# A change to a kernel

A Trainium2 kernel in Tile. Each change is traced through the code before it is run; then its result is given, and at the end why.

## The inputs

From the reference program:

~~~python
kernel_name = 'mk_xattn_seq_d4_seqx_r4_8806d8'
~~~

The reference program's inputs, by name, type and shape:

~~~text
x: float32 [8, 256, 320]
ctx_768: float32 [8, 120, 192]
L0_xattn_ln1_g: float32 [320]
L0_xattn_ln1_b: float32 [320]
L0_xattn_ln2_g: float32 [320]
L0_xattn_ln2_b: float32 [320]
L0_xattn_ln3_g: float32 [320]
L0_xattn_ln3_b: float32 [320]
L0_xattn_Wq1: float32 [320, 320]
L0_xattn_Wk1: float32 [320, 320]
L0_xattn_Wv1: float32 [320, 320]
L0_xattn_Wo1: float32 [320, 320]
L0_xattn_bo1: float32 [320]
L0_xattn_Wq2: float32 [320, 320]
L0_xattn_Wk2: float32 [192, 320]
L0_xattn_Wv2: float32 [192, 320]
L0_xattn_Wo2: float32 [320, 320]
L0_xattn_bo2: float32 [320]
L0_xattn_Wff1: float32 [320, 2560]
L0_xattn_bff1: float32 [2560]
L0_xattn_Wff2: float32 [1280, 320]
L0_xattn_bff2: float32 [320]
L1_xattn_n1_g: float32 [320]
L1_xattn_n1_b: float32 [320]
L1_xattn_q1: float32 [320, 320]
L1_xattn_k1: float32 [320, 320]
L1_xattn_v1: float32 [320, 320]
L1_xattn_o1_w: float32 [320, 320]
L1_xattn_o1_b: float32 [320]
L1_xattn_n2_g: float32 [320]
L1_xattn_n2_b: float32 [320]
L1_xattn_q2: float32 [320, 320]
L1_xattn_k2: float32 [192, 320]
L1_xattn_v2: float32 [192, 320]
L1_xattn_o2_w: float32 [320, 320]
L1_xattn_o2_b: float32 [320]
L1_xattn_n3_g: float32 [320]
L1_xattn_n3_b: float32 [320]
L1_xattn_ff_w1: float32 [320, 2560]
L1_xattn_ff_b1: float32 [2560]
L1_xattn_ff_w2: float32 [1280, 320]
L1_xattn_ff_b2: float32 [320]
L2_xattn_Wq: float32 [320, 320]
L2_xattn_Wk: float32 [192, 320]
L2_xattn_Wv: float32 [192, 320]
L2_xattn_Wk_ip: float32 [192, 320]
L2_xattn_Wv_ip: float32 [192, 320]
L2_xattn_Wo: float32 [320, 320]
L2_xattn_bo: float32 [320]
L3_xattn_Wq: float32 [320, 320]
L3_xattn_Wk: float32 [192, 320]
L3_xattn_Wv: float32 [192, 320]
L3_xattn_Wq_ca: float32 [4, 320]
L3_xattn_Wk_ca: float32 [192, 320]
L3_xattn_Wv_ca: float32 [192, 320]
L3_xattn_Wout: float32 [320, 320]
L3_xattn_b_out: float32 [320]
~~~

## The kernel

This version passes the check below. Parts that the changes do not touch are left out, as marked.

~~~python
from contextlib import ExitStack
from itertools import islice
import numpy as np
import concourse.bass as bass
import concourse.tile as tile
from concourse import bass_isa, mybir
from concourse._compat import with_exitstack
from concourse.masks import make_identity
F32 = mybir.dt.float32
BF16 = mybir.dt.bfloat16
AF = mybir.ActivationFunctionType
ALU = mybir.AluOpType
AX = mybir.AxisListType
PSUM = bass.MemoryType.PSUM
P = 128
B, N, C = 8, 256, 320
NT = B * N // P
TPB = N // P
M, CC = 120, 192
FF = 4 * C
NF = FF // P
TB = 512
EPS = 1e-5
MAGIC = 12582912.0
CH = [(0, 128), (1, 128), (2, 64)]
CHC = [(0, 128), (1, 64)]
H, D, PAD = 20, 16, 32
G = H * PAD // P
NIP = 16
NTXT = M - NIP
H3, D3, PAD3 = 8, 40, 64
G3 = H3 * PAD3 // P
T3 = 4
K3 = M - T3
Q3 = CC // 2
COL_LN = 0
COL_B1 = 36
COL_ONE = COL_B1 + 40
COL_TXT = COL_ONE + 3
COL_BMK = COL_TXT + 2
NCOL = COL_BMK + 3 * H3 * T3
BIAS = ["L0_xattn_bo1", "L0_xattn_bo2", "L0_xattn_bff2", "L1_xattn_o1_b", "L1_xattn_o2_b",
        "L1_xattn_ff_b2", "L2_xattn_bo", "L3_xattn_b_out"]
class Kernel:
    def __init__(self, ctx, tc, a, out):
        self.ctx, self.tc, self.nc, self.a, self.out = ctx, tc, tc.nc, a, out
        self.persist = ctx.enter_context(tc.tile_pool(name="persist", bufs=1))
        self.small = ctx.enter_context(tc.tile_pool(name="small", bufs=4))
        nc, pool = self.nc, self.persist
        self.x = pool.tile([P, NT, C], F32, name="x_sb")
        self.load_x(0, B)
        self.cols = pool.tile([P, NCOL], F32, name="cols_sb")
        nc.scalar.dma_start(self.cols, a["cols"])
        nc.scalar.dma_start(self.cols[64:, 2:COL_B1:3], a["cols"][:64, 2:COL_B1:3])
        self.ident = pool.tile([P, P], F32, name="ident")
        make_identity(nc, self.ident)
        self.ident16 = pool.tile([P, P], BF16, name="ident16")
        nc.vector.tensor_copy(self.ident16, self.ident)
        self.nhalf = pool.tile([P, TPB], F32, name="nhalf")
# ... lines 60 to 65 left out
    def load_ctx(self):
        src = self.a["ctxT"]
        for dst, s in ((self.ctxT[:, 0], src[:P]), (self.ctxT[:64, 1], src[P:]), (self.ctxT[64:, 1], src[P:])):
            self.nc.sync.dma_start(dst, s)
    def weight(self, pool, tag, name, bufs=1):
        src = self.a[name]
        k, n = src.shape
# ... lines 73 to 80 left out
        src = self.a[name]
# ... lines 82 to 87 left out
    def bias_row(self, pool, i):
        t = pool.tile([P, C], F32, tag="brow", name="brow", bufs=3)
        self.nc.scalar.dma_start(t, self.a["rows"][i : i + 1, :].to_broadcast([P, C]))
        return t
# ... lines 92 to 97 stand in the diff
    def open_flow(self, ctx):
        nc, tc = self.nc, self.tc
        self.ps_f = ctx.enter_context(tc.tile_pool(name="ps_f", bufs=3, space=PSUM))
        self.ps_a = ctx.enter_context(tc.tile_pool(name="ps_a", bufs=2, space=PSUM))
        self.fw = ctx.enter_context(tc.tile_pool(name="f_weights", bufs=1))
        self.fk = fk = ctx.enter_context(tc.tile_pool(name="f_keep", bufs=1))
        self.work = ctx.enter_context(tc.tile_pool(name="f_work", bufs=2))
        self.m32 = fk.tile([P, PAD], F32, name="m32")
        nc.vector.tensor_reduce(self.m32, self.ident.rearrange("p (j r) -> p r j", r=PAD), AX.X, ALU.add)
        self.half = fk.tile([P, 2], F32, name="half")
        nc.vector.tensor_reduce(self.half, self.m32.rearrange("p (s r) -> p s r", s=2), AX.X, ALU.add)
        self.count = 0
    def open_quant(self, pool):
# ... lines 111 to 116 left out
        self.rows = pool.tile([P, 3], F32, name="rows")
        for i in range(3):
            nc.vector.tensor_reduce(self.rows[:, i : i + 1], self.m32[:, 15 + G * i : 30], AX.X, ALU.add)
        nc.vector.tensor_scalar(self.fill, self.rows[:, 0:1], -1e6, 1e6, ALU.mult, ALU.add)
        nc.vector.tensor_scalar(self.rows[:, 1:], self.rows[:, 1:], -1.0, None, ALU.mult)
        self.sel = pool.tile([P, 2, G, P], BF16, name="sel")
        col = pool.tile([P, 2, G], F32, name="selc")
        for i in range(2):
            nc.vector.tensor_reduce(
                col[:, i], self.m32[:, : 15 * (i + 1)].rearrange("p (i g) -> p g i", g=G), AX.X, ALU.add
            )
            nc.vector.tensor_copy(self.sel[:, i], col[:, i].unsqueeze(2).to_broadcast([P, G, P]))
# ... lines 129 to 131 left out
        self.sums = pool.tile([P, B, N], F32, name="sums")
    def open_heads(self, ctx):
        nc = self.nc
        self.hp = fk = ctx.enter_context(self.tc.tile_pool(name="f_heads", bufs=1))
# ... lines 136 to 143 left out
        self.ones_ti = fk.tile([P, PAD], F32, name="ones_ti")
        for i in range(2):
            m = self.cols[:, COL_TXT + i : COL_TXT + i + 1]
# ... lines 147 to 158 stand in the diff
            self.nc.sync.dma_start(
                dst[:, 2 * P :].rearrange("p (h r) -> p h r", r=PAD)[:, :, :D],
                src[:, 2 * P :].rearrange("p (h d) -> p h d", d=D),
            )
        return w
# ... lines 164 to 172 stand in the diff
                dst[:, : 2 * P].rearrange("p (h d) -> p h d", d=D),
                s[:, : 4 * P].rearrange("p (h r) -> p h r", r=PAD)[:, :, :D],
            )
            self.nc.sync.dma_start(dst[:, 2 * P :], s[:, 4 * P :])
        return w
# ... lines 178 to 186 stand in the diff
        return w
    def weight_o(self, tag, name):
        src = self.a[name]
# ... lines 190 to 197 left out
        src = self.a[name]
# ... lines 199 to 203 left out
                    self.nc.sync.dma_start(w[r : r + D, g], src[h * D : (h + 1) * D])
        return w
    def pair(self):
# ... lines 207 to 213 stand in the diff
            return x
        mv = self.small.tile([P, TPB, 2], F32, tag="mv", name="mv")
        for t in range(TPB):
            st = self.small.tile([P, 6], F32, tag="bnst", name="bnst")
            nc.vector.bn_stats(st, x[:, t, :])
            nc.vector.bn_aggr(mv[:, t, :], st)
        ve = self.small.tile([P, TPB], F32, tag="ve", name="ve")
# ... lines 221 to 253 stand in the diff
            nc.scalar.activation(qT[:, s:4:2, :], src, AF.Identity, scale=self.half[:, s : s + 1])
        nc.scalar.copy(qT[:, 4, :], last)
    def put_k(self, kT, src, last, seg=0):
        nc = self.nc
        for s in range(2):
            r = D * (1 - s) + seg
            nc.scalar.activation(
                kT[:, s:4:2], src, AF.Identity, bias=self.m32[:, r : r + 1], scale=self.half[:, s : s + 1]
            )
        nc.scalar.activation(kT[:, 4], last, AF.Identity, bias=self.m32[:, D + seg : D + seg + 1])
    def put_v(self, v, src):
        dst = v.rearrange("p t (h s) c -> p t h s c", s=2)
        sv = src[:, :, : 2 * P].rearrange("p t (h s d) -> p t h s d", s=2, d=D)
        for s in range(2):
            self.nc.scalar.copy(dst[:, :, :8, s, s * D : (s + 1) * D], sv[:, :, :, s, :])
        self.nc.scalar.copy(v[:, :, 16:, :D], src[:, :, 2 * P : C].rearrange("p t (h d) -> p t h d", d=D))
    def max_scores(self, qT, kT, nk, segs, negm):
        nc = self.nc
        per = 512 // (TPB * nk)
        for g0 in range(0, G, per):
            gs = range(g0, min(G, g0 + per))
            s = [self.pair() for _ in range(2)]
            for g in gs:
                for t in range(TPB):
                    for j in range(4):
                        r, o = j * PAD, ((g - g0) * TPB + t) * nk
                        nc.tensor.matmul(
                            s[j // 2][:, j % 2, o : o + nk], qT[r : r + PAD, g, t * P : (t + 1) * P],
                            kT[r : r + PAD, g, :nk], start=True, stop=True,
                        )
            for i in range(2):
                sv = s[i][:, :, : len(gs) * TPB * nk].rearrange("p j (t k) -> p j t k", k=nk)
                for n, (k0, k1) in enumerate(segs):
# ... lines 287 to 305 left out
    def weighted(self, qT, kT, v, kc, ks, text_image, oT):
        nc, scale = self.nc, D ** -0.5
        nk = kc * ks
        per = 2 // kc
# ... lines 310 to 345 left out
        for g in range(G):
# ... lines 347 to 349 left out
            first, end = not shared or g % 2 == 0, not shared or g % 2 == 1
# ... lines 351 to 356 left out
    def project_out_steps(self, b, oT, wo, brow):
        nc = self.nc
        x = self.x[:, TPB * b : TPB * (b + 1), :]
        xb = self.work.tile([P, TPB, C], F32, tag="xb", name="xb", bufs=1)
        nc.gpsimd.tensor_tensor(xb, x, brow.unsqueeze(1).to_broadcast([P, TPB, C]), ALU.add)
        for t in range(TPB):
            yield
            po = self.pair()
            n = oT.shape[1]
            self.mm(po[:, 0, :C], [(oT[:, c, t * P : (t + 1) * P], wo[:, c, :]) for c in range(n)])
            nc.vector.tensor_tensor(x[:, t], po[:, 0, :C], xb[:, t], ALU.add)
    def all_max(self, dst, src):
        nc, n = self.nc, src.shape[1]
        ps = self.bank()
        nc.tensor.transpose(ps[:n, :P], src, self.ident)
        top = self.small.tile([4, 1], F32, tag="top", name="top")
        nc.vector.tensor_reduce(top[:n], ps[:n, :P], AX.X, ALU.max)
        row = self.work.tile([4, P], F32, tag="gl", name="row")
        nc.vector.tensor_copy(row[:n], top[:n].to_broadcast([n, P]))
        ps = self.bank()
        nc.tensor.transpose(ps[:, :n], row[:n], self.ident[:n, :n])
        nc.vector.tensor_copy(dst, ps[:, :n])
# ... lines 379 to 381 left out
    def heads_item(self, b, ln, w, brow, kind):
        nc = self.nc
        it = {}
        def project():
            xT = self.work.tile([P, 3, N], F32, tag="xT", name="xT")
            self.normed_T(b, xT, 0, ln)
            it["q"] = qT = self.hp.tile([P, G, N], F32, tag="qT", name="qT", bufs=3)
            nk = N if kind == "self" else M
            kT = self.hp.tile([P, G * N], F32, tag="kT", name="kT", bufs=3)[:, : G * nk]
            it["k"] = kT = kT.rearrange("p (g k) -> p g k", k=nk)
            it["v"] = v = self.vs[self.count % 3]
            self.count += 1
            if kind != "self":
# ... lines 395 to 421 stand in the diff
        def out():
            both = kind == "both"
            if both:
                oT = self.hp.tile([P, 4, 512], F32, tag="big", name="oT2", bufs=4)
                oT = oT.rearrange("p a n -> p (a n)")[:, : G * N].rearrange("p (g n) -> p g n", n=N)
            else:
                oT = self.work.tile([P, 3, N], F32, tag="oT", name="oT", bufs=1)
# ... lines 429 to 431 left out
        return project, tops, out
    def ff_item(self, blk, ln, which, func, w, brow):
        nc = self.nc
        (w1, w1c), w2 = w
        b1 = COL_B1 + 2 * NF * which
        it = {}
# ... lines 438 to 444 stand in the diff
            hT = [self.hp.tile([P, 4, 512], F32, tag="big", name="hT", bufs=4) for _ in range(3)]
            for i in range(NF):
                s = self.pair()
                for k, col in ((1, (NF + i) * P), (0, i * P)):
                    for c in range(2):
                        nc.tensor.matmul(s[:, k, :], w1[:, c, col : col + P], xT[:, c, :], start=c == 0, stop=False)
                for k in (1, 0):
                    r = 64 * k
                    nc.tensor.matmul(
                        s[:, k, :], w1c[r : r + 64, i * P : (i + 1) * P], xT[r : r + 64, 2, :], start=False, stop=True
                    )
                gl = self.work.tile([P, TB], F32, tag="gl", name="gl")
                nc.scalar.activation(gl, s[:, 1, :], func, bias=self.cols[:, b1 + NF + i : b1 + NF + i + 1])
                nc.vector.scalar_tensor_tensor(
                    hT[i // 4][:, i % 4, :], s[:, 0, :], self.cols[:, b1 + i : b1 + i + 1], gl, ALU.add, ALU.mult
                )
                yield
            for t0 in range(0, TB // P, TPB):
                j = blk * (TB // P) + t0
                x = self.x[:, j : j + TPB, :]
                xb = self.work.tile([P, TPB, C], F32, tag="xb", name="xb", bufs=1)
                nc.gpsimd.tensor_tensor(xb, x, brow.unsqueeze(1).to_broadcast([P, TPB, C]), ALU.add)
                po = self.pair()
                for t in range(TPB):
                    o = (t0 + t) * P
                    self.mm(po[:, t, :C], [(hT[i // 4][:, i % 4, o : o + P], w2[:, i, :]) for i in range(NF)])
                nc.vector.tensor_tensor(x, po[:, :, :C], xb, ALU.add)
                yield
        return lambda: iter(()), project, out
# ... lines 474 to 487 left out
    def run_flow(self, items, before={}, after={}):
# ... lines 489 to 504 left out
    def open_context(self, pool, dram):
# ... lines 506 to 508 left out
        self.kd["last"] = dram.tile([P, B, G3, K3], F32, name="kd_last")
        self.vd["last"] = dram.tile([P, B, H3, PAD3], F32, name="vd_last")
# ... lines 511 to 513 left out
    def context_steps(self):
        nc, pool = self.nc, self.cp
        def weight(tag, name, bufs=1):
# ... lines 517 to 520 left out
            for dst, s in ((w[:, 0], src[:P]), (w[:64, 1], src[P:]), (w[64:, 1], src[P:])):
                if padded:
# ... lines 523 to 526 left out
                    dst, s = dst[:, 2 * P :], s[:, 4 * P :]
# ... lines 528 to 537 left out
        def keys_to(ps, w, cols, b, k0, k1):
            n = b.stop - b.start
            k = k1 - k0
            for o, gs in cols:
                outs = [ps[:, i, o : o + n * k].rearrange("p (b k) -> p b k", b=n) for i in range(len(gs))]
# ... lines 543 to 578 left out
        for b in range(B):
            ps = values(w2, (b, b), M)
            st = self.vst[b % 2].rearrange("p (h d) -> p h d", d=PAD)
            for i in range(2):
                nc.scalar.activation(
                    st[:M, :, i * D : (i + 1) * D], ps[:M, i, :C].rearrange("p (h d) -> p h d", d=D), AF.Identity,
                    scale=self.cols[:M, COL_TXT + i : COL_TXT + i + 1],
# ... lines 586 to 589 left out
        ps = self.pair()
# ... lines 591 to 598 left out
        for b in range(0, B, 2):
            ps = values((w2, w2), (b, b + 1), K3)
            for i in range(2):
                st = self.vst[i][:, : H3 * PAD3].rearrange("p (h d) -> p h d", d=PAD3)
                if b == 0:
                    zero = self.ident[:, :1].unsqueeze(2).to_broadcast([P, H3, PAD3 - D3])
                    nc.scalar.activation(st[:, :, D3:], zero, AF.Identity, scale=0.0)
                nc.scalar.copy(st[:K3, :, :D3], ps[:K3, i, :C].rearrange("p (h d) -> p h d", d=D3))
                nc.sync.dma_start(self.vd["last"][:K3, b + i], st[:K3])
            yield
        for b in range(0, B, 2):
            ps = self.pair()
            keys_to(ps, w, ((0, (0, 1)), (2 * K3, (2, 3))), slice(b, b + 2), 0, K3)
            st = pool.tile([P, 2, G3, K3], F32, tag="ks", name="kst")
            pv = ps[:, :, : 4 * K3].rearrange("p i (g b k) -> p g i b k", g=2, b=2)
            for i in range(2):
                for g in range(2):
                    nc.scalar.activation(
                        st[:, i, 2 * g : 2 * g + 2], pv[:, g, :, i], AF.Identity,
                        bias=self.cols[:, COL_ONE + 2 : COL_ONE + 3],
                    )
                nc.sync.dma_start(self.kd["last"][:, b + i], st[:, i])
            yield
    def weight_rows3(self, pool, tag, name):
        src = self.a[name]
        w = pool.tile([P, 3, H3, PAD3], F32, tag=tag, name=tag)
        self.nc.gpsimd.memset(w, 0.0)
        for h in range(H3):
            r = h * D3
            while r < (h + 1) * D3:
# ... lines 629 to 638 stand in the diff
        src = self.a[name]
        w = pool.tile([P, G3, C], F32, tag=tag, name=tag)
        self.nc.gpsimd.memset(w, 0.0)
        for h in range(H3):
            r = h % 2 * PAD3
            self.nc.sync.dma_start(w[r : r + D3, h // 2, :], src[h * D3 : (h + 1) * D3])
        return w
    def open_last(self, pool, w):
        nc = self.nc
        HT = H3 * T3
# ... lines 649 to 651 left out
        wq_ca = pool.tile([T3, C], F32, name="wq_ca")
        nc.sync.dma_start(wq_ca, self.a["L3_xattn_Wq_ca"])
        wz = w["z"] = pool.tile([P, 3, H3, PAD], F32, name="wz")
        nc.gpsimd.memset(wz, 0.0)
        ones = w["ones"] = pool.tile([P, PAD3], F32, name="ones3")
        nc.gpsimd.memset(ones, 1.0)
        k2, v2T = (self.work.tile([P, 3, B * HT], F32, tag="xh", name=n) for n in ("k2", "v2T"))
        wk2 = w["k2"] = pool.tile([P, 3, B * HT], F32, name="wk2")
        v2W = w["v2"] = pool.tile([P, B * HT // P, C], F32, name="v2W")
        pairs = lambda m: self.cols[:, COL_BMK + m * HT : COL_BMK + (m + 1) * HT]
        def first():
            ps = self.bank()
            for c, n in CH:
                nc.tensor.transpose(ps[:n, c * T3 : (c + 1) * T3], wq_ca[:, c * P : c * P + n], self.ident[:T3, :T3])
            for c, n in CH:
                nc.vector.tensor_tensor(
# ... lines 668 to 673 stand in the diff
                yield
                ps = self.pair()
                for m, rows in CH:
                    o = ps[:rows, m // 2, m % 2 * B * HT : (m % 2 + 1) * B * HT]
                    self.mm(
                        o.rearrange("p (b h t) -> p b h t", h=H3, t=T3),
                        [(wt[:n, c, m * P : m * P + rows], rep[c]) for c, n in CHC],
                    )
                    nc.vector.tensor_tensor(
                        dst[:rows, m].rearrange("p (b k) -> p b k", k=HT), o.rearrange("p (b k) -> p b k", k=HT),
                        pairs(m)[:rows].unsqueeze(1).to_broadcast([rows, B, HT]), ALU.mult,
                    )
        def second():
            ps = self.pair()
            for m, rows in CH:
                o = ps[:rows, m // 2, m % 2 * B * HT : (m % 2 + 1) * B * HT]
                self.mm(o, [(w["wqT"][:n, c, m * P : m * P + rows], k2[:n, c]) for c, n in CH])
                nc.scalar.copy(wk2[:rows, m, :], o)
            yield
            ps = self.pair()
            for i in range(B * HT // P):
                self.mm(ps[:, i, :C], [(v2T[:n, c, i * P : (i + 1) * P], w["wo_rows"][:n, c, :]) for c, n in CH])
            nc.scalar.copy(v2W, ps[:, :, :C])
        return first, second, lambda: iter(())
    def last_item(self, b, w, brow, to):
        nc = self.nc
        HT = H3 * T3
        scale = D3 ** -0.5
        it = {}
# ... lines 703 to 715 stand in the diff
            z = it["z"] = kz[:, 512 : 512 + 2 * N].rearrange("p (g n) -> p g n", n=N)
            vu = self.vs[self.count % 3].rearrange("p t h d -> p (t h d)")
            self.count += 1
            v = it["v"] = vu[:, : H3 * PAD3].rearrange("p (h d) -> p h d", d=PAD3)
            u = it["u"] = vu[:, 512 : 512 + TPB * H3 * PAD].rearrange("p (t h r) -> p t h r", h=H3, r=PAD)
            cs = it["c"] = w["pool"].tile([P, 2, CC], F32, tag="cs", name="cs", bufs=3)
            nc.gpsimd.memset(cs, 0.0)
            for j in range(4):
                nc.sync.dma_start(
                    cs[j * PAD : j * PAD + T3], self.a["ca"][:, b].unsqueeze(1).to_broadcast([T3, 2, CC])
                )
            nc.sync.dma_start(kT, self.kd["last"][:, b])
            nc.sync.dma_start(v[:K3], self.vd["last"][:K3, b])
            bd = self.work.tile([P, 3, 4, HT], F32, tag="xh", name="bd")
            for c, n in CH:
                nh = 4 if c < 2 else 2
                mask = self.cols[:n, COL_BMK + c * HT : COL_BMK + (c + 1) * HT].rearrange("p (h t) -> p h t", t=T3)
                nc.gpsimd.tensor_tensor(
                    bd[:n, c, :nh, :], w["k2"][:n, c, b * HT : (b + 1) * HT].unsqueeze(1).to_broadcast([n, nh, HT]),
                    mask[:, 3 * c : 3 * c + nh, 0].unsqueeze(2).to_broadcast([n, nh, HT]), ALU.mult,
# ... lines 736 to 764 stand in the diff
            negc = self.small.tile([P, 4, 2, 2], F32, tag="negc", name="negc")
            for g0 in range(0, G3, 2):
                s = self.pair()
                for i in range(2):
                    for t in range(TPB):
                        for j in range(2):
                            r, o = j * PAD3, (i * TPB + t) * K3
                            nc.tensor.matmul(
                                s[:, j, o : o + K3], qT[r : r + PAD3, g0 + i, t * P : (t + 1) * P],
                                kT[r : r + PAD3, g0 + i, :], start=True, stop=True,
# ... lines 775 to 780 left out
            for g in range(2):
                s = [self.pair() for _ in range(2)]
# ... lines 783 to 795 left out
            nT = self.work.tile([8, 2 * N], F32, tag="nT", name="nT3", bufs=1)
            ps = self.bank()
# ... lines 798 to 810 left out
        def out():
            qT, kT, z, cs, v, u = (it[n] for n in "qkzcvu")
# ... lines 813 to 840 left out
            oc = self.work.tile([P, 2, CC], F32, tag="xh", name="oc")
# ... lines 842 to 900 left out
            ps = self.bank()
            r = b * HT % P
            p2v = p2.rearrange("p (t h) k -> p t (h k)", t=2)
            self.mm(ps[r : r + HT, :N], [(p2v[:, t, :], w["sel"][:, t, :]) for t in range(2)])
            pT = self.work.tile([P, N], F32, tag="gl", name="pT")
            nc.scalar.copy(pT[r : r + HT], ps[r : r + HT, :N])
            x = self.x[:, TPB * b : TPB * (b + 1), :]
            xb = self.work.tile([P, TPB, C], F32, tag="xb", name="xb", bufs=1)
            nc.gpsimd.tensor_tensor(xb, x, brow.unsqueeze(1).to_broadcast([P, TPB, C]), ALU.add)
            yield
            po = self.pair()
            for t in range(TPB):
                o = slice(t * P, (t + 1) * P)
                terms = [(oT[:, g, o], w["wo"][:, g, :]) for g in range(G3)]
                self.mm(po[:, t, :C], terms + [(pT[r : r + HT, o], w["v2"][r : r + HT, b * HT // P, :])])
                nc.vector.tensor_tensor(x[:, t], po[:, t, :C], xb[:, t], ALU.add)
                nc.sync.dma_start(to[b, o, :], x[:, t])
        return project, tops, out
class Quant:
    def __init__(self, k, pool, kpool, ln, w, brow, cross):
        self.k, self.pool, self.kpool, self.ln, self.w, self.brow, self.cross = k, pool, kpool, ln, w, brow, cross
        self.kc, self.ks = (1, M) if cross else (TPB, P)
        self.nk = self.kc * self.ks
        per = 2 // self.kc
        self.units = [(range(g, min(G, g + per)), h) for g in range(0, G, per) for h in range(2)]
        nc = k.nc
        n = "c" if cross else "s"
        self.am = pool.tile([P, 3, B], F32, name=f"am_{n}")
# ... lines 929 to 936 stand in the diff
        )
    def project_all(self):
        k, nc, w = self.k, self.k.nc, self.w
        x = k.normed(0, self.ln)
        for b in range(B):
            xT = k.work.tile([P, 3, N], F32, tag="xT", name="xT")
            k.turned(x, xT, 0, self.ln)
            if b + 1 < B:
                x = k.normed(b + 1, self.ln)
            q = self.q[b] = self.pool.tile([P, 3 * N], F32, tag="Q", name="Q", bufs=B)
# ... lines 947 to 962 stand in the diff
    def keys_all(self):
        k, nc, w = self.k, self.k.nc, self.w
        for b in range(B):
            kt = self.kk[b] = self.kpool.tile([P, 3 * M], F32, tag="K2", name="K2", bufs=B)
            ps = k.pair()
            for m in range(3):
                k.mm(
# ... lines 970 to 972 left out
            nc.scalar.copy(kt, ps[:, 0, : 3 * M])
            yield
    def values_all(self):
        k, nc, w = self.k, self.k.nc, self.w
        for b in range(B):
            v = self.v[b] = self.kpool.tile([P, 1, C], F32, tag="V2", name="V2", bufs=B)
            ps = k.pair()
            k.mm(ps[:M, 0, :C], [(k.ctxT[:, c, b, :], w["v"][:, c, :]) for c in range(2)])
            nc.scalar.copy(v[:M, 0, :], ps[:M, 0, :C])
            self.top(2, b, v[:M])
            yield
    def queries_all(self):
        k, nc, w = self.k, self.k.nc, self.w
        x, xT = {}, {}
        def norm(b):
            x[b] = k.normed(b, self.ln, on=nc.gpsimd)
        def turn(b):
# ... lines 990 to 1002 stand in the diff
                    todo[r - 5 * b](b)
            yield
    def steps(self):
# ... lines 1006 to 1011 left out
        nc.vector.tensor_scalar(sc[:, 9:10], sc[:, 3:4], sc[:, 4:5], D ** -0.5, ALU.mult, ALU.mult)
        ic = k.small.tile([P, 1], F32, tag="ic", name="ic")
        nc.vector.reciprocal(ic, sc[:, 9:10])
        nc.vector.tensor_scalar(sc[:, 10:11], ic, -1.0, k.rows[:, 0:1], ALU.mult, ALU.mult)
    def step_of(self, i, j):
        nc, sc = self.k.nc, self.sc
        nc.vector.tensor_scalar(sc[:, 3 + i : 3 + j], sc[:, i:j], 1e-8, 1.0 / 127.0, ALU.max, ALU.mult)
        nc.vector.reciprocal(sc[:, 6 + i : 6 + j], sc[:, 3 + i : 3 + j])
    def whole(self, b, fast=False):
# ... lines 1021 to 1023 left out
        tk = k.work.tile([P, 3 * N], F32, tag="xT", name="tk")
        nc.gpsimd.tensor_scalar(tk[:, : 3 * nk], kt, sc[:, 7:8], MAGIC, ALU.mult, ALU.add)
        yield
        tq = k.work.tile([P, 3 * N], F32, tag="xh", name="tq")
        to.tensor_scalar(tq, q, sc[:, 6:7], MAGIC, ALU.mult, ALU.add)
        yield
        kh = self.kk[b] = kt.bitcast(BF16)[:, : 5 * nk].rearrange("p (c n) -> p c n", n=nk)
        to.tensor_scalar(
            kh[:, :3].rearrange("p c n -> p (c n)"), tk[:, : 3 * nk], MAGIC, k.half[:, 0:1], ALU.subtract, ALU.mult
        )
        yield
        to.tensor_scalar(
            kh[:, 3:].rearrange("p c n -> p (c n)"), tk[:, : 2 * nk], MAGIC, k.half[:, 1:2], ALU.subtract, ALU.mult
# ... lines 1037 to 1040 left out
    def whole_v(self, b):
        k, nc, sc, ks, kc = self.k, self.k.nc, self.sc, self.ks, self.kc
        v = self.v[b]
        tv = k.work.tile([P, TPB, C], F32, tag="xh", name="tv")
# ... lines 1045 to 1048 left out
        dst = vh[:ks, :kc].rearrange("p t (h s) c -> p t h s c", s=2)
        src = tv[:ks, :kc, : 2 * P].rearrange("p t (h s d) -> p t h s d", s=2, d=D)
# ... lines 1051 to 1069 left out
    def operands(self, b, g, j):
        r, m = j * PAD, g // 2
        rows = slice(r, r + PAD)
# ... lines 1073 to 1133 left out
        for ps in s:
# ... lines 1135 to 1138 left out
    def sums_all(self):
        k, nc, kc, ks = self.k, self.k.nc, self.kc, self.ks
        st, todo = {}, []
        def add(b, g, c, es, at):
# ... lines 1143 to 1145 left out
            end = g == G - 1 and c == kc - 1
# ... lines 1147 to 1197 left out
    def out_all(self):
# ... lines 1199 to 1202 left out
        def values(b, gs, w):
            for n, g in enumerate(gs):
# ... lines 1205 to 1207 left out
                at = g // 2 % 2 * N
                for c in range(kc):
                    for j in range(4):
                        i = (n * kc + c) * N
                        nc.tensor.matmul(
                            o[j * PAD : (j + 1) * PAD, at : at + N], self.v[b][:ks, c, k.head(g, j), :],
                            w[:ks, j, i : i + N], start=g in (0, 4) and c == 0, stop=g in (3, 4) and c == kc - 1,
                            skip_group_check=True,
                        )
                if g in (3, 4):
# ... lines 1218 to 1220 left out
                    dst = oT[:, :2, :] if g == 3 else oT[:, 2:, :]
# ... lines 1222 to 1232 left out
        def project(b):
            yield from k.project_out_steps(b, st.pop(("oT", b)), self.w["o"], self.brow)
# ... lines 1235 to 1237 left out
        todo, projects = [], {}
# ... lines 1239 to 1261 left out
def kernel_body(ctx: ExitStack, tc: tile.TileContext, a, out):
    k = Kernel(ctx, tc, a, out)
    with ExitStack() as es:
# ... lines 1265 to 1275 left out
        dram = es.enter_context(tc.tile_pool(name="ahead", bufs=1, space=bass.MemoryType.DRAM))
        ff = ExitStack()
        with tc.tile_pool(name="l0", bufs=1) as pool:
            k.open_quant(pool)
            with tc.tile_pool(name="l0_keys", bufs=1, side="right") as kpool:
# ... lines 1281 to 1295 left out
            with tc.tile_pool(name="context", bufs=1, side="right") as cp:
# ... lines 1297 to 1341 left out
        before = {12: load_cross, 24: load_both}
# ... lines 1343 to 1352 left out
def _constants():
    p = np.arange(P)
    one = [p % PAD == D, p % PAD == D + 1, p % PAD3 == D3, p < NTXT, (p >= NTXT) & (p < M)]
# ... lines 1356 to 1358 left out
    cols = np.concatenate([np.stack(one, 1), bmk.reshape(P, -1)], 1).astype(np.float32)
# ... lines 1360 to 1363 left out
def _layout(inputs):
    i = {k: np.asarray(v) for k, v in inputs.items()}
    cols, bmv, sel = _constants()
# ... lines 1367 to 1407 left out
~~~

## The check

Each version is built for the chip and then run in the instruction-level simulator with its race detector on. The run must end, and the outputs must be finite and agree with the reference within bounds. A version can fail by a data race, a semaphore race, a deadlock, NaN or inf, wrong values, a read of memory that it has not written, or a refusal by the build. The simulator fills memory that was never written with NaN and refuses most reads of bytes that still belong to an earlier tile. Tile gives a tile its slot at its first write; tiles of one tag take their slots in the order in which the code first writes them, while other ready work may be reordered; a deadlock over slots is found when the kernel is built.

## Change 1, to the kernel above

~~~diff
--- before.py
+++ after.py
@@ -92,6 +92,21 @@
     def mm(self, out, pairs):
         for i, (l, r) in enumerate(pairs):
             self.nc.tensor.matmul(out, l, r, start=i == 0, stop=i == len(pairs) - 1)
+    def duo(self, outs, terms):
+        n = len(terms[0]) - 1
+        for c in range(n):
+            for o, t in zip(outs, terms):
+                self.nc.tensor.matmul(o, *t[c], start=c == 0, stop=False)
+        for o, t in zip(outs, terms):
+            self.nc.tensor.matmul(o, *t[n], start=False, stop=True)
+    @staticmethod
+    def by_weight(w, x, m, i):
+        s, h = slice(m * P, (m + 1) * P), slice(64 * i, 64 * (i + 1))
+        return [(w[:, c, s], x[:, c, :]) for c in range(2)] + [(w[h, 2, s], x[h, 2, :])]
+    @staticmethod
+    def by_token(w, x, t, i):
+        s, h = slice(t * P, (t + 1) * P), slice(64 * i, 64 * (i + 1))
+        return [(x[:, c, s], w[:, c, :]) for c in range(2)] + [(x[h, 2, s], w[h, 2, :])]
     @staticmethod
     def head(g, j):
         return 8 * (g // 2) + 2 * j + g % 2 if g < G - 1 else 4 * g + j
@@ -147,12 +162,13 @@
             nc.vector.tensor_copy(self.ones_ti[:, i * D : (i + 1) * D], m.to_broadcast([P, D]))
     def rows_of(self, w, src):
         if src.shape[0] == C:
-            return [(w[:, 0], src[:P]), (w[:, 1], src[P : 2 * P]), (w[64:, 2], src[2 * P :])]
+            return [(w[:, 0], src[:P]), (w[:, 1], src[P : 2 * P])] + [(w[i : i + 64, 2], src[2 * P :]) for i in (0, 64)]
         return [(w[:, 0], src[:P]), (w[:64, 1], src[P:])]
     def weight_q(self, tag, name):
         n = -(-self.a[name].shape[0] // P)
         w = self.fw.tile([P, n, 3 * P], F32, tag=tag, name=tag)
-        self.nc.gpsimd.memset(w[:64, 2] if n == 3 else w[64:, 1], 0.0)
+        if n == 2:
+            self.nc.gpsimd.memset(w[64:, 1], 0.0)
         self.nc.gpsimd.memset(w[:, :, 2 * P :], 0.0)
         for dst, src in self.rows_of(w, self.a[name]):
             self.nc.sync.dma_start(dst[:, : 2 * P], src[:, : 2 * P])
@@ -164,9 +180,7 @@
     def weight_k(self, tag, name, pool=None):
         src = self.a[name]
         w = (pool or self.fw).tile([P, -(-src.shape[0] // P), 3 * P], F32, tag=tag, name=tag)
-        if src.shape[0] == C:
-            self.nc.gpsimd.memset(w[:64, 2], 0.0)
-        else:
+        if src.shape[0] == CC:
             self.nc.gpsimd.memset(w[64:, 1], 0.0)
         for dst, s in self.rows_of(w, src):
             self.nc.sync.dma_start(
@@ -178,9 +192,7 @@
     def weight_v(self, tag, name, pool=None):
         src = self.a[name]
         w = (pool or self.fw).tile([P, -(-src.shape[0] // P), C], F32, tag=tag, name=tag)
-        if src.shape[0] == C:
-            self.nc.gpsimd.memset(w[:64, 2], 0.0)
-        else:
+        if src.shape[0] == CC:
             self.nc.gpsimd.memset(w[64:, 1], 0.0)
         for dst, s in self.rows_of(w, src):
             self.nc.sync.dma_start(dst, s)
@@ -207,7 +219,7 @@
         return self.ps_f.tile([P, 2, 512], F32, tag="f", name="pf")
     def bank(self):
         return self.ps_a.tile([P, 512], F32, tag="a", name="pa")
-    def normed(self, b, ln, twice=False, on=None):
+    def normed(self, b, ln, on=None):
         nc = self.nc
         x = self.x[:, TPB * b : TPB * (b + 1), :]
         if ln is None:
@@ -221,33 +233,32 @@
         nc.vector.tensor_scalar(ve, mv[:, :, 1], EPS, None, ALU.add)
         rstd = self.small.tile([P, TPB], F32, tag="rstd", name="rstd")
         nc.gpsimd.tensor_tensor(rstd, ve, self.nhalf, ALU.pow)
-        xh = self.work.tile([P, TPB, 3 * P], F32, tag="xh", name="xh")
+        xh = self.work.tile([P, TPB, C], F32, tag="xh", name="xh")
         for t in range(TPB):
-            for c0, c1, off in ((0, C, 0), (C - 64, C, 64))[: 1 + twice]:
-                (on or nc.vector).tensor_scalar(
-                    xh[:, t, c0 + off : c1 + off], x[:, t, c0:c1], mv[:, t, 0:1], rstd[:, t : t + 1],
-                    ALU.subtract, ALU.mult,
-                )
+            (on or nc.vector).tensor_scalar(
+                xh[:, t], x[:, t], mv[:, t, 0:1], rstd[:, t : t + 1], ALU.subtract, ALU.mult
+            )
         return xh
-    def turned(self, x, dst, at, ln=None, twice=False):
+    def turned(self, x, dst, at, ln=None):
         nc = self.nc
         ps = self.pair()
-        for i, c0 in enumerate((0, P, 2 * P if twice else C - P)):
+        for i, n in CH:
             for t in range(TPB):
                 o = i % 2 * N + t * P
-                nc.tensor.transpose(ps[:, i // 2, o : o + P], x[:, t, c0 : c0 + P], self.ident)
+                nc.tensor.transpose(ps[:n, i // 2, o : o + P], x[:, t, i * P : i * P + n], self.ident)
         if ln is None:
             nc.scalar.copy(dst[:, :2, at : at + N], ps[:, 0, :].rearrange("p (c n) -> p c n", c=2))
-            nc.scalar.copy(dst[:, 2, at : at + N], ps[:, 1, :N])
+            for r in (0, 64):
+                nc.scalar.copy(dst[r : r + 64, 2, at : at + N], ps[:64, 1, :N])
             return
-        for i in range(3):
+        for i, r, n in ((0, 0, P), (1, 0, P), (2, 0, 64), (2, 64, 64)):
             g = COL_LN + 6 * ln + i
             nc.scalar.activation(
-                dst[:, i, at : at + N], ps[:, i // 2, i % 2 * N : (i % 2 + 1) * N], AF.Identity,
-                bias=self.cols[:, g + 3 : g + 4], scale=self.cols[:, g : g + 1],
+                dst[r : r + n, i, at : at + N], ps[:n, i // 2, i % 2 * N : (i % 2 + 1) * N], AF.Identity,
+                bias=self.cols[r : r + n, g + 3 : g + 4], scale=self.cols[r : r + n, g : g + 1],
             )
-    def normed_T(self, b, dst, at, ln=None, twice=False):
-        self.turned(self.normed(b, ln, twice), dst, at, ln, twice)
+    def normed_T(self, b, dst, at, ln=None):
+        self.turned(self.normed(b, ln), dst, at, ln)
     def put_q(self, qT, src, last):
         nc = self.nc
         for s in range(2):
@@ -395,27 +406,24 @@
                 nc.sync.dma_start(kT, self.kd[kind][:, b])
                 nc.sync.dma_start(v[:M, 0], self.vd[kind][:M, b])
             yield
-            chunks = lambda wt, m: [(wt[:, c, m * P : (m + 1) * P], xT[:, c, :]) for c in range(3)]
+            two = lambda wt, m, n: [self.by_weight(wt[i], xT, m[i], i) for i in range(n)]
             if kind == "self":
                 ps = self.pair()
-                for m in range(2):
-                    self.mm(ps[:, m, :N], chunks(w["q"], m))
-                    self.mm(ps[:, m, N:], chunks(w["k"], m))
-                last = self.bank()
-                self.mm(last[:, :N], chunks(w["q"], 2))
-                self.mm(last[:, N:], chunks(w["k"], 2))
-                self.put_q(qT, ps[:, :, :N], last[:, :N])
-                self.put_k(kT, ps[:, :, N:], last[:, N:])
+                for n, o in (("q", 0), ("k", N)):
+                    self.duo([ps[:, m, o : o + N] for m in range(2)], two((w[n], w[n]), (0, 1), 2))
+                last = self.pair()
+                self.duo([last[:, i, :N] for i in range(2)], two((w["q"], w["k"]), (2, 2), 2))
+                self.put_q(qT, ps[:, :, :N], last[:, 0, :N])
+                self.put_k(kT, ps[:, :, N:], last[:, 1, :N])
                 yield
                 ps = self.pair()
-                for t in range(TPB):
-                    self.mm(ps[:, t, :C], [(xT[:, c, t * P : (t + 1) * P], w["v"][:, c, :]) for c in range(3)])
+                self.duo([ps[:, t, :C] for t in range(TPB)], [self.by_token(w["v"], xT, t, t) for t in range(TPB)])
                 self.put_v(v, ps[:, :, :C])
                 return
             ps = self.pair()
-            for m in range(3):
-                self.mm(ps[:, m // 2, m % 2 * N : (m % 2 + 1) * N], chunks(w["q"], m))
-            self.put_q(qT, ps[:, 0, :].rearrange("p (c n) -> p c n", c=2), ps[:, 1, :N])
+            self.duo([ps[:, m, :N] for m in range(2)], two((w["q"], w["q"]), (0, 1), 2))
+            self.duo([ps[:, 0, N:]], two((w["q"],), (2,), 1))
+            self.put_q(qT, ps[:, :, :N], ps[:, 0, N:])
         def tops():
             segs = [(0, N)] if kind == "self" else [(0, M)] if kind == "cross" else [(0, NTXT), (NTXT, M)]
             yield from self.top_scores(it["q"], it["k"], segs[-1][1], segs)
@@ -438,7 +446,7 @@
         def project():
             it["x"] = xT = self.hp.tile([P, 3, TB], F32, tag="qT", name="xTf", bufs=3)
             for i in range(TB // N):
-                self.normed_T(blk * (TB // N) + i, xT, i * N, ln, twice=True)
+                self.normed_T(blk * (TB // N) + i, xT, i * N, ln)
                 yield
         def out():
             xT = it["x"]
@@ -629,10 +637,11 @@
                 c = r // P
                 end = min((h + 1) * D3, (c + 1) * P)
                 s = h * PAD3 + r - h * D3
-                self.nc.sync.dma_start(
-                    w[r - c * P : end - c * P, c, :, :D3],
-                    src[s : s + end - r].rearrange("k (h d) -> k h d", d=D3),
-                )
+                for up in (0, 64)[: 1 + (c == 2)]:
+                    self.nc.sync.dma_start(
+                        w[up + r - c * P : up + end - c * P, c, :, :D3],
+                        src[s : s + end - r].rearrange("k (h d) -> k h d", d=D3),
+                    )
                 r = end
         return w.rearrange("p c h d -> p c (h d)")
     def weight_heads3(self, pool, tag, name):
@@ -668,6 +677,7 @@
                     wz[:n, c, :, :T3], pairs(c)[:n].rearrange("p (h t) -> p h t", t=T3),
                     ps[:n, c * T3 : (c + 1) * T3].unsqueeze(1).to_broadcast([n, H3, T3]), ALU.mult,
                 )
+            nc.scalar.copy(wz[64:, 2], wz[:64, 2])
             yield
             rep = [self.ctxT[:n, c, :, K3:].unsqueeze(2).to_broadcast([n, B, H3, T3]) for c, n in CHC]
             for dst, wt in ((k2, w["wk_ca"]), (v2T, w["wv_ca"])):
@@ -703,13 +713,7 @@
         def project():
             x = self.x[:, TPB * b : TPB * (b + 1), :]
             xT = self.work.tile([P, 3, N], F32, tag="xT", name="xT")
-            ps = self.pair()
-            for c, n in CH:
-                for t in range(TPB):
-                    o = c % 2 * N + t * P
-                    nc.tensor.transpose(ps[:n, c // 2, o : o + P], x[:, t, c * P : c * P + n], self.ident)
-            nc.scalar.copy(xT[:, :2, :], ps[:, 0, :].rearrange("p (c n) -> p c n", c=2))
-            nc.scalar.copy(xT[:64, 2, :], ps[:64, 1, :N])
+            self.turned(x, xT, 0)
             qT = it["q"] = self.hp.tile([P, G3, N], F32, tag="qT", name="qT3", bufs=3)
             kz = self.hp.tile([P, G * N], F32, tag="kT", name="kz", bufs=3)
             kT = it["k"] = kz[:, : G3 * K3].rearrange("p (g k) -> p g k", k=K3)
@@ -736,29 +740,28 @@
                 )
             yield
             ps = self.pair()
-            for g in range(G3):
-                self.mm(
-                    ps[:, g // 2, g % 2 * N : (g % 2 + 1) * N],
-                    [(w["wq"][:n, c, g * P : (g + 1) * P], xT[:n, c, :]) for c, n in CH],
+            for r in range(2):
+                self.duo(
+                    [ps[:, i, r * N : (r + 1) * N] for i in range(2)],
+                    [self.by_weight(w["wq"], xT, 2 * r + i, i) for i in range(2)],
                 )
-            nc.scalar.copy(qT, ps.rearrange("p i (g n) -> p (i g) n", n=N))
+            nc.scalar.copy(
+                qT.rearrange("p (r i) n -> p r i n", i=2), ps.rearrange("p i (r n) -> p r i n", n=N)
+            )
             yield
             ps = self.pair()
             wz = w["z"].rearrange("p c h r -> p c (h r)")
-            for g in range(2):
-                self.mm(ps[:, 0, g * N : (g + 1) * N], [(wz[:n, c, g * P : (g + 1) * P], xT[:n, c, :]) for c, n in CH])
+            self.duo([ps[:, g, :N] for g in range(2)], [self.by_weight(wz, xT, g, g) for g in range(2)])
             for t in range(TPB):
                 for c, n in CH:
-                    o, nh = t * N + 3 * c * HT, 4 if c < 2 else 2
+                    o, nh = N + 3 * c * HT, 4 if c < 2 else 2
                     nc.tensor.matmul(
-                        ps[:, 1, o : o + nh * HT], xT[:n, c, t * P : (t + 1) * P],
-                        bd[:n, c, :nh, :].rearrange("p h r -> p (h r)"), start=t == 0 and c == 0,
-                        stop=t == TPB - 1 and c == 2, skip_group_check=True,
+                        ps[:, t, o : o + nh * HT], xT[:n, c, t * P : (t + 1) * P],
+                        bd[:n, c, :nh, :].rearrange("p h r -> p (h r)"), start=c == 0, stop=c == 2,
+                        skip_group_check=True,
                     )
-            nc.scalar.activation(
-                z, ps[:, 0, :].rearrange("p (g n) -> p g n", n=N), AF.Identity, bias=self.m32[:, T3 : T3 + 1]
-            )
-            nc.scalar.copy(u, ps[:, 1, :].rearrange("p (t h r) -> p t h r", h=H3, r=PAD))
+            nc.scalar.activation(z, ps[:, :, :N], AF.Identity, bias=self.m32[:, T3 : T3 + 1])
+            nc.scalar.copy(u, ps[:, :, N:].rearrange("p t (h r) -> p t h r", r=PAD))
         def tops():
             qT, kT, z, cs = it["q"], it["k"], it["z"], it["c"]
             negm = self.small.tile([P, 2, G3, TPB], F32, tag="negm", name="negm3")
@@ -929,8 +932,6 @@
         nc.gpsimd.memset(self.am, 0.0)
         self.sc = pool.tile([P, 16], F32, name=f"sc_{n}")
         self.q, self.kk, self.v = {}, {}, {}
-    def chunks(self, wt, xT, m):
-        return [(wt[:, c, m * P : (m + 1) * P], xT[:, c, :]) for c in range(3)]
     def top(self, i, b, src):
         self.k.nc.vector.tensor_reduce(
             self.am[: src.shape[0], i, b : b + 1], src, AX.XY if i == 2 else AX.X, ALU.max, apply_absolute_value=True
@@ -947,16 +948,16 @@
             kt = self.kk[b] = self.kpool.tile([P, 3 * N], F32, tag="K", name="K", bufs=B)
             v = self.v[b] = self.kpool.tile([P, TPB, C], F32, tag="V", name="V", bufs=B)
             ps = k.pair()
-            for t in range(TPB):
-                k.mm(ps[:, t, :C], [(xT[:, c, t * P : (t + 1) * P], w["v"][:, c, :]) for c in range(3)])
+            k.duo([ps[:, t, :C] for t in range(TPB)], [k.by_token(w["v"], xT, t, t) for t in range(TPB)])
             nc.scalar.copy(v, ps[:, :, :C])
             qv, kv = (a.rearrange("p (c n) -> p c n", c=3) for a in (q, kt))
-            for dst, n in ((qv, "q"), (kv, "k")):
-                ps = k.pair()
-                for m in range(3):
-                    k.mm(ps[:, m // 2, m % 2 * N : (m % 2 + 1) * N], self.chunks(w[n], xT, m))
-                nc.scalar.copy(dst[:, :2], ps[:, 0, :].rearrange("p (c n) -> p c n", c=2))
-                nc.scalar.copy(dst[:, 2], ps[:, 1, :N])
+            pq, pk = k.pair(), k.pair()
+            for ps, n in ((pq, "q"), (pk, "k")):
+                k.duo([ps[:, m, :N] for m in range(2)], [k.by_weight(w[n], xT, m, m) for m in range(2)])
+            k.duo([pq[:, 0, N:], pk[:, 1, N:]], [k.by_weight(w[n], xT, 2, i) for i, n in enumerate("qk")])
+            for i, (dst, ps) in enumerate(((qv, pq), (kv, pk))):
+                nc.scalar.copy(dst[:, :2], ps[:, :, :N])
+                nc.scalar.copy(dst[:, 2], ps[:, i, N:])
             self.top(2, b, v)
             self.top(0, b, q)
             self.top(1, b, kt)
@@ -990,13 +991,14 @@
             xT[b] = k.work.tile([P, 3, N], F32, tag="xT", name="xT")
             k.turned(x.pop(b), xT[b], 0, self.ln)
             self.q[b] = self.pool.tile([P, 3 * N], F32, tag="Q", name="Q", bufs=B)
-        def project(b, m):
+        def project(b, ms):
             ps = k.pair()
-            k.mm(ps[:, 0, :N], self.chunks(w["q"], xT[b], m))
-            nc.scalar.copy(self.q[b][:, m * N : (m + 1) * N], ps[:, 0, :N])
-            if m == 2:
+            k.duo([ps[:, i, :N] for i in range(len(ms))], [k.by_weight(w["q"], xT[b], m, i) for i, m in enumerate(ms)])
+            dst = self.q[b][:, ms[0] * N : (ms[-1] + 1) * N]
+            nc.scalar.copy(dst.rearrange("p (m n) -> p m n", n=N), ps[:, : len(ms), :N])
+            if len(ms) == 1:
                 self.top(0, b, self.q[b])
-        todo = {0: norm, 2: turn, 3: lambda b: project(b, 0), 6: lambda b: project(b, 1), 7: lambda b: project(b, 2)}
+        todo = {0: norm, 2: turn, 3: lambda b: project(b, (0, 1)), 7: lambda b: project(b, (2,))}
         for r in range(5 * B + 3):
             for b in range(B):
                 if r - 5 * b in todo:
~~~

### Trace

1. Hunks in order.
- `duo`, `by_weight`, `by_token`: interleaved PSUM groups; chunk 2 becomes a K=64 matmul on partitions `64*i:64*(i+1)`.
- `rows_of`, `weight_q/k/v`: rows 256:320 go to both halves of `w[:, 2]`; the memset of `w[:64, 2]` goes.
- `normed`: `twice` removed, `xh` shrinks to `[P, TPB, C]`.
- `turned`: chunk 2 is transposed into `ps[:64, 1]` and copied to both halves of `dst[:, 2]`.
- `heads_item`: `duo` projections; `last` moves from tag "a" to tag "f".
- `ff_item`: drops `twice=True`.
- `weight_rows3`: chunk 2 is loaded at `up` 0 and 64.
- `first`: new `nc.scalar.copy(wz[64:, 2], wz[:64, 2])`.
- `last_item`: uses `turned`; q through `duo`; z in `ps[:, g, :N]`, u in `ps[:, t, N:]`.
- `Quant`: `chunks` removed; `project_all` holds `pq`, `pk`; `queries_all` projects (0,1) then (2,).

2. `duo` and banks. The Trainium skill (PSUM — Partial Sum Buffer) states that a start clears the written-bits of the whole bank on the quadrants written, not the data, and that different row tiles may not write one bank at once. A pair `[P, 2, 512]` F32 is two banks. Do two open groups share a bank? Outputs: `ps[:, 0]`/`ps[:, 1]`, `last[:, 0]`/`last[:, 1]`, `pq[:, 0, N:]`/`pk[:, 1, N:]`. Each is a different bank. Row tiles: bank 0 always gets i=0 (rows 0:64), bank 1 always i=1 (rows 64:128), including `pq` bank 0 with i=0 and `pk` bank 1 with i=1. The single `duo([ps[:, 0, N:]])` uses i=0 in bank 0. The u matmul with c=2 uses rows 0:64 into bank t; for t=1 that is bank 1, where z's last matmul used rows 64:128. Between them stand t=0's three matmuls and t=1's c=0 and c=1 matmuls on all 128 rows. The exposure is small, and no printed semaphore covers it; it stays a possible conflict.

3. Sequential groups in one bank. Self attention: q closes in columns 0:256 with `stop=True`, then k starts in 256:512. The start clears bits only, so q's data remains for `put_q`. The same holds for `pq[:, 0, N:]` and for z before u. No finished group is accumulated again.

4. Weights. `w[:, 2]` is now written on 0:64 and 64:128 with `src[256:]`. In `weight_q` the DMA fills columns 0:256 and the first D of each 32-column head in 256:384; `memset(w[:, :, 2 * P :], 0.0)` covers the gaps on all partitions. `weight_k` fills `dst[:, :256]` and `dst[:, 256:]` for each entry, `weight_v` the whole row. The CC case keeps its memset. Every `w[h, 2, s]` read has a writer. The output weight that meets `oT` chunk 2 is loaded in `weight_o`, which is mostly left out and unchanged.

5. `turned` with `ln`. i=2, n=64: `o = 0 + t*128`, `ps[:64, 1, o:o+128]` from `x[:, t, 256:320]`, inside the 320 columns of `xh`. Reads are `ps[:64, 1, 0:256]`, all written. Scale and bias: g = 6·ln+2 and g+3 both lie in `2:COL_B1:3`. `dma_start(self.cols[64:, 2:COL_B1:3], a["cols"][:64, 2:COL_B1:3])` copies the lower half to the upper, so rows 0:64 and 64:128 hold the same values for features 256:319. The entry (2, 64, 64) reads PSUM partitions 0:64, writes 64:128, with bias and scale at 64:128. Is that shift legal? The Trainium skill does not say for ScalarE; the start-partition check it lists concerns VectorE SBUF inputs. All starts are quadrant starts (0, 64). This stays an open risk of refusal. The values are right because both halves of the columns agree.

6. `ff_item`. It reads `xT[r : r + 64, 2, :]` for r=64 and 0. The old `twice` path put features 256:319 on both halves; the new `turned` does too. Equivalent.

7. `heads_item` layouts. Cross: m=0 goes to `ps[:, 0, :N]`, m=1 to `ps[:, 1, :N]`, m=2 to `ps[:, 0, N:]`; `put_q(qT, ps[:, :, :N], ps[:, 0, N:])` receives [P, 2, N] in order m=0,1. Self: `last[:, 0, :N]` is q chunk 2, `last[:, 1, :N]` is k chunk 2. Two "f" pairs are live of three, both read before the `yield`. The slots suffice.

8. `weight_rows3`. h=6 spans r=240..280: c=1 to 256, then c=2 with rows 0:24 and 64:88. h=7: r=280..320, rows 24:64 and 88:128. The upper half mirrors the lower, within 128. `wz[64:, 2]` is copied after the `tensor_tensor` that writes `wz[:64, 2, :, :T3]`, the rest being memset zeros; the ranges are disjoint and Tile tracks the dependency. Which loader fills `w["wq"]` is left out; `wq[:n, c, g*P:(g+1)*P]` matches the 512 columns of `weight_rows3`.

9. `last_item` q. r=0: g=0 to bank 0 columns 0:256, g=1 to bank 1; r=1: g=2, 3 at 256:512. The copy maps `qT[(r i)]` = g=2r+i to `ps[i, r]`. Consistent.

10. `last_item` u. HT=32. For each t: c=0, o=256, width 128, columns 256:384, start; c=1, o=256+96=352, columns 352:480; c=2, o=256+192=448, width 64, columns 448:512, stop. The start on bank t clears its bits. c=1 adds on 352:384 (head 3, features 120:160 straddle 128) and overwrites 384:480; c=2 adds on 448:480 (head 6) and overwrites 480:512. Each t now owns a bank, and `start=c == 0` is given per t. `ps[:, :, N:]` is 8×32 per t, matching `u`. `bd[:64, 2, :2]` and `xT[:64, 2]` are written. Sound.

11. `project_all`. The v pair is allocated, written and copied; then `pq`, `pk`: at most three slots, and v's release depends only on its own copy. First writes run v, pq, pk in code order; the next `turned` waits on the copy of an earlier pair, which needs nothing later. No cycle appears among printed lines. `dst[:, :2]` takes m=0,1; `dst[:, 2]` takes `pq[:, 0, N:]` and `pk[:, 1, N:]`, the ranges written.

12. `queries_all`. ms=(0,1): dst is columns 0:512 of Q as [P,2,N] from `ps[:, :2, :N]`. ms=(2,): columns 512:768 from `ps[:, :1, :N]`, then `top`. Last trip b=7: r=35+7=42, inside `range(43)`. `xT` has two slots: turn(b) at 5b+2, last read at 5b+7, turn(b+2) at 5b+12. Tag "xh" keeps size 3·N from `tq`, so space does not grow.

13. Weighing. No unwritten read, wrong index or slot cycle was found. Two possibilities remain: a refusal of the shifted activation of step 5, and the row-tile meeting in bank 1 of step 2, separated by full-height matmuls. The riskiest new access is `xT[64:128, 2]` against `w[64:128, 2]`; it is closed by the `(2, 64, 64)` entry or the `for r in (0, 64)` copies in `turned`, and by the `for i in (0, 64)` in `rows_of`, the `up` loop in `weight_rows3` and the `wz` copy. The version is forecast to pass.

Verdict before the run: it passes the check (chance of passing: 72 in 100).

### Result

The version failed with a data race.

~~~text
PsumBankConflict: PSUM bank conflict (core 0): PE WRITE(pf_14800) and the earlier PE WRITE(pf_14800) both use PSUM bank 5, partitions 0-31, and nothing orders them: the earlier instruction is PE instruction #11740 and engine PE is only synchronized with PE instructions through #11718. PSUM collision: two Tensor Engine matmuls from different row tiles (stationary operands at SBUF partitions 64 and 0, tiling mode 64x128) write the same PSUM bank quadrant (partitions 0-127 and 0-127) without ordering. The PE array runs different row tiles of one tiling mode concurrently; on trn2 this is NRT error 1004 (PSUM_COLLISION) at 4 or more fp32 columns per matmul and silently wrong sums at 1-2 columns.
Prior Instruction I-14806 :  PE Matmult out=[dt.float32@pf_14800_set+512:[[1024, 128], [1, 256]]] in=[dt.float32@xT_14688_set+49664:[[768, 64], [1, 256]], dt.float32@wz_13286_set+49792:[[768, 64], [1, 128]]] start_tensor_calc=False stop_tensor_calc=True tile_size=(64, 128) tile_position=(64, 0) 
Current Instruction I-14812 :  PE Matmult out=[dt.float32@pf_14800_set+960:[[1024, 128], [1, 64]]] in=[dt.float32@bd_14709_set+256:[[384, 64], [1, 64]], dt.float32@xT_14688_set+640:[[768, 64], [1, 128]]] start_tensor_calc=False stop_tensor_calc=True tile_size=(64, 128) tile_position=(0, 0)  update:S[PE_49]+=12
~~~

## Trying a fix

Step 2 names this meeting. Prior I-14806 is z, g=1 (`wz`, offset 512, rows 64:128); current I-14812 is u, t=1, c=2 (offset 960 = 512 + 448, rows 0:64). Bank 1 needs one row tile, hence `bd` rows 64:128 filled.

~~~diff
--- before.py
+++ after.py
@@ -741,4 +741,5 @@
             yield
             ps = self.pair()
+            nc.scalar.copy(bd[64:, 2, :2], bd[:64, 2, :2])
             for r in range(2):
                 self.duo(
@@ -756,7 +757,8 @@
                 for c, n in CH:
                     o, nh = N + 3 * c * HT, 4 if c < 2 else 2
+                    r = 64 * t if c == 2 else 0
                     nc.tensor.matmul(
-                        ps[:, t, o : o + nh * HT], xT[:n, c, t * P : (t + 1) * P],
-                        bd[:n, c, :nh, :].rearrange("p h r -> p (h r)"), start=c == 0, stop=c == 2,
+                        ps[:, t, o : o + nh * HT], xT[r : r + n, c, t * P : (t + 1) * P],
+                        bd[r : r + n, c, :nh, :].rearrange("p h r -> p (h r)"), start=c == 0, stop=c == 2,
                         skip_group_check=True,
                     )
~~~

In this pair every K=64 matmul into bank 0 now uses rows 0:64 and every one into bank 1 rows 64:128. `turned` fills both halves of `xT[:, 2]`, and the new copy fills the upper half of `bd`, inside the existing tile. The copy shifts partitions as the `wz` copy does and adds one ScalarE access to a slot of tag "xh". A later fault in left-out lines is the main remaining risk. Chance of passing: 87 in 100.

The patched version passed the check.

The pass confirms that the unordered meeting of row tiles in bank 1 was the fault and that the `bd` copy builds; the patched version was not run on a chip. The patch cures the fault by keeping bank t on row tile t and adds no wait between TensorE writes. All of the change stays, at the cost of one extra ScalarE copy per item. The two hunks were not tested apart.

## Why change 1 failed

The rule in the Trainium skill (PSUM — Partial Sum Buffer) decides: two row tiles of one tiling mode may not write one bank and quadrant unless software orders them, and neither disjoint columns nor queue order supplies that. Before the change, z and u both took chunk 2 from rows 0:64, with z in bank 0 and u in bank 1.

The skill records error 1004 on a chip when such writes overlap; whether they overlap across five intervening matmuls was not run.

The trace in hindsight. The forecast was wrong. Step 2 named the exact pair, then discounted it: "The exposure is small, and no printed semaphore covers it; it stays a possible conflict." Step 13 ranked it below a pass because it was "separated by full-height matmuls". The assumption was that intervening matmuls on the PE queue order two row tiles; the rule cited in step 2 grants no exemption for distance. A race check reports missing order, not likelihood, so "no printed semaphore covers it" was already the finding.

Step 2's "bank 1 always i=1" holds for `duo` only; the step itself then names the exception, the u loop. Step 13's "separated by full-height matmuls" passes over one of the five: t=0's c=2 matmul uses rows 0:64, so four of five are full-height. Step 10's "Sound" checked columns, written-bits and that the operands are written, but not row tiles. The shifted activation of step 5 was built without refusal, and the patched version keeps it and passes.

To carry over. When a change introduces matmuls of fewer than 128 rows at different start partitions, list for each PSUM bank and quadrant of a tile the row tile of every such matmul that writes it, including loops outside the new helper. Two different row tiles of one tiling mode in one bank and quadrant with only queue order between them count as a conflict, even with full-height matmuls in between.
